# A change to a kernel

A Trainium2 kernel in raw Bass. Each change is traced through the code before it is run; then its result is given, and at the end why.

## The inputs

From the reference program:

~~~python
kernel_name = 'mk_macaron_d2_jaxref_r8_bc55f7'
~~~

The reference program's inputs, by name, type and shape:

~~~text
L0_attn_x: float32 [8, 512, 128]
L0_attn_Wq: float32 [1024, 128]
L0_attn_Wk: float32 [1024, 128]
L0_attn_Wv: float32 [1024, 128]
L0_attn_Wo: float32 [128, 1024]
L0_attn_bo: float32 [128]
L0_ffn_w_gate: float32 [352, 128]
L0_ffn_w_up: float32 [352, 128]
L0_ffn_w_down: float32 [128, 352]
L1_attn_w_qkv: float32 [6, 128, 384]
L1_attn_w_out: float32 [6, 128, 128]
L1_attn_b_out: float32 [6, 128]
L1_attn_gamma: float32 [6, 128]
L1_attn_beta: float32 [6, 128]
L1_ffn_Wg: float32 [8, 128]
L1_ffn_W1: float32 [8, 256, 128]
L1_ffn_W2: float32 [8, 256, 128]
L1_ffn_W3: float32 [8, 128, 256]
~~~

## The kernel

This version passes the check below. Parts that the changes do not touch are left out, as marked.

~~~python
from contextlib import ExitStack
import concourse.bass as bass
from concourse import mybir
F32 = mybir.dt.float32
I32 = mybir.dt.int32
F16 = mybir.dt.float16
BF16 = mybir.dt.bfloat16
ALU = mybir.AluOpType
ACT = mybir.ActivationFunctionType
AX = mybir.AxisListType
ds = bass.ds
P = 128
NB = 8
TPB = 4
SEQ = TPB * P
NT = NB * TPB
HEADS, DH = 16, 64
# ... lines 18 to 21 left out
BLK = 16
E = 8
EH = 256
DEPTH = 6
REGION = NT * P + P
NTILES = 2 * NT + 8
DUMP = NTILES * P
ROW = 144
LN_EPS = 1e-5
SM_EPS = 1e-10
W_ATTN = 64.0
# ... lines 33 to 39 left out
    def __init__(self, eng, sem, base=0):
        self.eng, self.sem, self.base, self.n = eng, sem, base, 0
    def link(self, ins):
        self.n += 1
        ins.then_inc(self.sem, 1)
        self.eng.wait_ge(self.sem, self.base + self.n)
LN_LINKS = 15
FP4_LINKS = 8
def ln_stats(nc, ch, src, w, summed=False):
# ... lines 49 to 54 left out
    var, y, s, mean, gap = (w[x][:, 0:n] for x in ("var", "rstd", "tmp", "mean", "gap"))
    v.tensor_tensor(mean, even[:, :, 1], odd[:, :, 1], ALU.add)
    v.tensor_tensor(gap, even[:, :, 1], odd[:, :, 1], ALU.subtract)
    ch.link(v.scalar_tensor_tensor(out=s, in0=even[:, :, 2], scalar=P * LN_EPS, in1=odd[:, :, 2], op0=ALU.add, op1=ALU.add))
    v.tensor_scalar(mean, mean, 0.5, None, ALU.mult)
    ch.link(v.scalar_tensor_tensor(out=gap, in0=gap, scalar=0.25, in1=gap, op0=ALU.mult, op1=ALU.mult))
    ch.link(v.scalar_tensor_tensor(out=var, in0=s, scalar=1.0 / P, in1=gap, op0=ALU.mult, op1=ALU.add))
# ... lines 62 to 64 left out
        ch.link(v.scalar_tensor_tensor(out=s, in0=s, scalar=-0.5, in1=var, op0=ALU.mult, op1=ALU.mult))
        ch.link(v.scalar_tensor_tensor(out=y, in0=s, scalar=1.5, in1=y, op0=ALU.add, op1=ALU.mult))
def ln_rstd_on_pool(nc, ch, w):
    p = nc.gpsimd
    even, odd = w["stats"][:, :, 0:3], w["stats"][:, :, 3:6]
    var, y, s, mean, gap = (w[x][:] for x in ("var", "rstd", "tmp", "mean", "gap"))
# ... lines 71 to 83 left out
        last = p.tensor_tensor(y, y, s, ALU.mult)
        ch.link(last)
def ln_apply(nc, src, dst, w, first=0):
    for t in range(src.shape[1]):
        c = slice(first + t, first + t + 1)
        last = nc.vector.tensor_scalar(dst[:, t, :], src[:, t, :], w["mean"][:, c], w["rstd"][:, c], ALU.subtract, ALU.mult)
    return last
def layer_norm(nc, ch, src, dst, w, summed=False):
    ln_stats(nc, ch, src, w, summed)
    ch.link(ln_apply(nc, src, dst, w))
def fp4_grid(nc, ch, src, q, scale, w):
# ... lines 95 to 99 left out
    wide = lambda a: a.unsqueeze(2).to_broadcast([P, nb, BLK])
    ch.link(nc.vector.tensor_reduce(amax, blk(src), AX.X, ALU.max, apply_absolute_value=True))
# ... lines 102 to 120 left out
    ch.link(nc.vector.scalar_tensor_tensor(out=ratio, in0=square, scalar=FLOOR, in1=ratio, op0=ALU.add, op1=ALU.add))
# ... lines 122 to 126 left out
def ln_scratch(sb, tag, n=TPB):
    return {"stats": sb(f"{tag}_stats", [P, n, 6]), **{x: sb(f"{tag}_{x}", [P, n]) for x in ("mean", "gap", "var", "rstd", "tmp")}}
GATE_BATCHES = 2
GATE_TILES = GATE_BATCHES * TPB
GATE_CHUNKS = NT // GATE_TILES
def gate_store(s, split_weights):
    wide = [P, GATE_TILES, E]
    store = {n: s.sb(f"gate_{n}", wide) for n in ("rest", "key", "is1", "is2", "at1", "at2", "place")}
    store.update({n: s.sb(f"gate_{n}", [P, GATE_TILES]) for n in ("v1", "v2", "k1", "ex", "p1", "shift")})
    store["chosen"] = [s.sb(f"gate_chosen{i}", wide, F16) for i in range(2)]
    store["xTb"] = [split_weights[:, i, :] for i in range(2)]
    store["logits"] = s.sb("gate_logits", [P, NT, E])
    store["before"], store["here"] = s.sb("gate_before", [P, GATE_CHUNKS + 1, E], F16), s.sb("gate_here", [P, E])
# ... lines 140 to 145 stand in the diff
    return slice(c * GATE_TILES, (c + 1) * GATE_TILES)
def gate_constants(nc, pool, gate, rows, first, last):
    p = nc.gpsimd
    p.memset(gate["earlier"][:], 1.0)
    p.memset(gate["ones"][:], 1.0)
    p.memset(gate["before"][:, 0, :], 0.0)
    for k in range(2):
        p.memset(rows[k][:, :, P:ROW], 0.0)
# ... lines 154 to 157 left out
                    pattern=[[1, P]], channel_multiplier=-1)
# ... lines 159 to 167 stand in the diff
    ch.link(nc.gpsimd.tensor_tensor(gate["shift"][:], w["mean"][:], w["rstd"][:], ALU.mult))
# ... lines 169 to 177 stand in the diff
    return last
def gate_logits(nc, mem, out, b):
    for t in range(TPB):
        last = nc.tensor.matmul(out[:, t * E:(t + 1) * E], mem["gate"]["xTb"][b % 2][:, t * P:(t + 1) * P], mem["wgT"][:], start=True,
                                stop=True)
    return last
def gate_pick(nc, ch, mem, src, value, onehot):
    v, gate = nc.vector, mem["gate"]
    wide = [P, GATE_TILES, E]
    bc = lambda a: a.unsqueeze(2).to_broadcast(wide)
# ... lines 188 to 192 left out
def gate_first_choice(nc, ch, mem, lg):
    gate_pick(nc, ch, mem, lg, mem["gate"]["v1"], mem["gate"]["is1"])
def gate_second_choice(nc, ch, mem, lg):
    v, gate = nc.vector, mem["gate"]
    ch.link(v.scalar_tensor_tensor(out=gate["rest"][:], in0=gate["is1"][:], scalar=-3e38, in1=lg, op0=ALU.mult, op1=ALU.add))
    gate_pick(nc, ch, mem, gate["rest"][:], gate["v2"], gate["is2"])
    return v.tensor_tensor(gate["v2"][:], gate["v2"][:], gate["v1"][:], ALU.subtract)
def gate_chosen(nc, gate, c):
    return nc.vector.tensor_tensor(gate["chosen"][c % 2][:], gate["is1"][:], gate["is2"][:], ALU.add)
def gate_count(nc, ch, gate, c):
    ch.link(nc.vector.tensor_reduce(gate["here"][:], gate["chosen"][c % 2][:].rearrange("p t e -> p e t"), AX.X, ALU.add))
    return nc.vector.tensor_tensor(gate["before"][:, c + 1, :], gate["before"][:, c, :], gate["here"][:], ALU.add)
def gate_weights(nc, ch, gate, rows, c):
    v, own = nc.vector, gate_rows(c)
    ch.link(v.tensor_scalar(gate["p1"][:], gate["ex"][:], 1.0, None, ALU.add))
    ch.link(v.reciprocal(rows[0][:, own, P + 1:P + 2].rearrange("p t o -> p (t o)"), gate["p1"][:]))
    v.tensor_tensor(rows[1][:, own, P + 1], gate["ex"][:], rows[0][:, own, P + 1], ALU.mult)
def gate_places(nc, gate, out, c):
    sel, n = gate["chosen"][c % 2], GATE_TILES * E
    nc.tensor.matmul(out[:, 0:n], gate["earlier"][:], sel[:].rearrange("p t e -> p (t e)"), start=True, stop=False, skip_group_check=True)
    nc.tensor.matmul(out[:, 0:n].rearrange("p (t e) -> p t e", e=E), gate["ones"][:],
                     gate["before"][:, c, :].unsqueeze(1).to_broadcast([P, GATE_TILES, E]), start=False, stop=False, skip_group_check=True)
    for t in range(GATE_TILES - 1):
        later = GATE_TILES - 1 - t
        last = nc.tensor.matmul(out[:, (t + 1) * E:n].rearrange("p (t e) -> p t e", e=E), gate["ones"][:],
                                sel[:, t, :].unsqueeze(1).to_broadcast([P, later, E]), start=False, stop=(t == GATE_TILES - 2),
                                skip_group_check=True)
    return last
def gate_slots(nc, ch, gate, ranks, c):
    v = nc.vector
    wide = [P, GATE_TILES, E]
    ch.link(v.tensor_tensor(gate["place"][:], ranks.rearrange("p (t e) -> p t e", e=E),
                            gate["step"][:, 0:E].unsqueeze(1).to_broadcast(wide), ALU.add))
    v.tensor_tensor(gate["at1"][:], gate["is1"][:], gate["place"][:], ALU.mult)
    ch.link(v.tensor_tensor(gate["at2"][:], gate["is2"][:], gate["place"][:], ALU.mult))
    v.tensor_reduce(gate["slot_f"][:, 0, :], gate["at1"][:], AX.X, ALU.add)
    ch.link(v.tensor_reduce(gate["slot_f"][:, 1, :], gate["at2"][:], AX.X, ALU.add))
    return v.tensor_copy(gate["slot"][:, :, gate_rows(c)], gate["slot_f"][:])
class Scope:
    def __init__(self, nc, ctx, tag):
        self.nc, self.ctx, self.tag, self.sems = nc, ctx, tag, []
    def sb(self, name, shape, dt=F32):
        return self.ctx.enter_context(self.nc.sbuf_tensor(f"{self.tag}_{name}", shape, dt))
    def bank(self, name, n=1):
        shape = [P, 512] if n == 1 else [P, n, 512]
        return self.ctx.enter_context(self.nc.psum_tensor(f"{self.tag}_{name}", shape, F32))
    def sem(self, name):
        self.sems.append(self.ctx.enter_context(self.nc.semaphore(f"{self.tag}_{name}")))
        return self.sems[-1]
def clear_spent(sp, mem):
    for sem in mem["spent"]:
        sp.sem_clear(sem)
def load_stage(nc, mem, dram):
    with ExitStack() as ctx:
# ... lines 247 to 255 left out
        zeroed, loaded, chain, q_done, dq_done, turned = (
            s.sem(n) for n in ("zeroed", "loaded", "chain", "q_done", "dq_done", "turned"))
        REST = INTER - 2 * P
        with nc.Block() as block:
# ... lines 260 to 282 left out
            def _(pool):
                ident = mem["ident"]
                nc.gpsimd.memset(ident[:], 0.0).then_inc(dq_done, 1)
# ... lines 286 to 294 left out
            def _(dve):
# ... lines 296 to 302 left out
                nc.vector.sem_inc(q_done, 1)
                fp4_grid(nc, ch, wd[:], q_d[:], sc_d[:], w)
                nc.vector.sem_inc(q_done, 1)
# ... lines 306 to 313 left out
                        last = nc.tensor.transpose(banks[i][:, j * P:(j + 1) * P], src[:, j * P:(j + 1) * P], mem["ident"][:])
                    last.then_inc(turned, 1)
        mem["spent"] = s.sems
def ffn_stage(nc, mem, tag, splits=(), w_loaded=None, dram=None, ahead=None, gate=None):
    UT = 2
    SIZES = (2, 4, 4, 4, 2)
    FIRST = (0, 2, 6, 10, 14)
    GROUPS = len(SIZES)
# ... lines 322 to 326 left out
    halves_before = [sum(halves[:g]) for g in range(GROUPS)]
# ... lines 328 to 336 left out
    with ExitStack() as ctx:
# ... lines 338 to 340 left out
        shift = s.sb("shift", [P, NT])
        called = s.sb("called", [P, 1])
# ... lines 343 to 355 left out
        hq = [s.sb(f"hq{i}", [P, UT, INTER_PAD]) for i in range(2)]
        hqT = [s.sb(f"hqT{i}", [P, UT, INTER_PAD]) for i in range(2)]
        gated, up, turn_h = (s.bank(n, UT) for n in ("gate", "up", "turn_h"))
        turn_x, down = s.bank("turn_x"), s.bank("down")
        (chain, known, centred, xn_done, xr_done, xs_done, xg_done, xq_done, x_turned, xqT_ready) = (s.sem(n) for n in (
            "chain", "known", "centred", "xn_done", "xr_done", "xs_done", "xg_done", "xq_done", "x_turned", "xqT_ready"))
        (gu_done, silu_done, h_done, hr_done, hs_done, hg_done, hq_done, h_turned, hqT_ready, down_done, added, padded, w_scaled,
         w_hi) = (s.sem(n) for n in ("gu_done", "silu_done", "h_done", "hr_done", "hs_done", "hg_done", "hq_done", "h_turned",
                                     "hqT_ready", "down_done", "added", "padded", "w_scaled", "w_hi"))
# ... lines 365 to 375 stand in the diff
                clear_spent(sp, mem)
                if dram is None:
                    return
                sp.dma_start(mem["w12T"][:, :, 0:EH], dram["w1T"]).then_inc(mem["moe_w_loaded"], 16)
                sp.dma_start(mem["w12T"][:, :, EH:2 * EH], dram["w2T"]).then_inc(mem["moe_w_loaded"], 16)
                sp.dma_start(mem["w3T"][:], dram["w3T"].rearrange("e (j p) d -> p e j d", p=P)).then_inc(mem["moe_w_loaded"], 16)
                sp.dma_start(mem["wgT"][:], dram["wgT"]).then_inc(mem["moe_w_loaded"], 16)
# ... lines 383 to 387 left out
                sp.dma_start(mem["boutb"][:], dram["b_out"].to_broadcast([P, DEPTH, P])).then_inc(mem["l1_w_loaded"], 16)
            @block.vector
            def _(dve):
# ... lines 391 to 419 left out
                def stats(first, last):
                    dve.wait_ge(added, last)
                    for t in range(first * UT, last * UT):
                        done = v.bn_stats(mem["x_stats"][:, t, :], mem["x"][:, t, :])
                    return done
                ln_stats(nc, ch, mem["x"][:], lnw, True)
                v.tensor_scalar(shift[:], lnw["mean"][:], -1.0, None, ALU.mult).then_inc(known, 1)
# ... lines 427 to 436 left out
                counted = 0
                for n in range(UNITS):
# ... lines 439 to 441 left out
                    v.sem_inc(h_done, 1)
# ... lines 443 to 450 left out
                    elif n in ratio_at:
# ... lines 452 to 463 stand in the diff
                    add(n)
# ... lines 465 to 483 stand in the diff
                nc.gpsimd.memset(hq[1][:, :, INTER:INTER_PAD], 0.0).then_inc(padded, 1)
                def x_rescale(g, j):
                    pool.wait_ge(xg_done, g + 1 - READY)
                    if g > READY:
                        pool.wait_ge(x_turned, halves_before[g])
# ... lines 489 to 494 left out
                gate_chain = Chain(pool, gate_links)
                if gate:
                    gate_constants(nc, pool, gate, rows, gate_first, gate_set)
                for n in range(UNITS):
# ... lines 499 to 507 left out
                    nc.gpsimd.tensor_tensor(
                        hq[i][:, :, 0:INTER].rearrange("p t (b k) -> p t b k", k=BLK),
# ... lines 510 to 519 stand in the diff
                        pool.wait_ge(w_hi, k + 1)
                        nc.gpsimd.tensor_tensor(lo, src, hi, ALU.subtract)
            @block.scalar
            def _(act):
                def silu_gate(n):
                    act.wait_ge(gu_done, n + 1)
                    nc.scalar.activation(silu[:], gated[:, :, 0:INTER], ACT.Silu).then_inc(silu_done, 1)
                def h_squares(n):
                    act.wait_ge(hr_done, n + 1)
                    nc.scalar.activation(h_square[:], h_ratio[:], ACT.Square, scale=CURVE).then_inc(hs_done, 1)
                def x_squares(g):
                    act.wait_ge(xr_done, g + 1 - READY)
                    n = SIZES[g] * UT * P
                    nc.scalar.activation(x_square[:, 0:n], x_ratio[:, 0:n], ACT.Square, scale=CURVE).then_inc(xs_done, 1)
                def h_out(n):
                    act.wait_ge(h_turned, n + 1)
                    nc.scalar.copy(hqT[n % 2][:], turn_h[:, :, 0:INTER_PAD]).then_inc(hqT_ready, 1)
                def x_out(g, j):
                    act.wait_ge(x_turned, halves_before[g] + j + 1)
                    nc.scalar.copy(xqT[g % 2][:, j * HALF:(j + 1) * HALF], turn_x[:]).then_inc(xqT_ready, 1)
                def norm(g, first, last):
# ... lines 541 to 543 left out
                    for k in range(first, min(last, 2 * n)):
                        c = start + k % n
                        if k < n:
                            done = nc.scalar.activation(xn[:, k, :], mem["x"][:, c, :], ACT.Identity, bias=shift[:, c:c + 1])
                            if k == n - 1:
                                done.then_inc(centred, 1)
                                act.wait_ge(centred, g - 1)
                        else:
                            done = nc.scalar.activation(xn[:, k - n, :], xn[:, k - n, :], ACT.Identity, scale=lnw["rstd"][:, c:c + 1])
                            if k == 2 * n - 1:
                                done.then_inc(xn_done, 1)
# ... lines 555 to 566 left out
                for n in range(UNITS):
# ... lines 568 to 585 left out
                    if 0 <= k < len(splits):
                        src, hi, lo, scale = splits[k]
                        if phase == 0:
                            if k == 0:
                                act.wait_ge(*w_loaded)
                            nc.scalar.mul(src, src, scale).then_inc(w_scaled, 1)
# ... lines 592 to 610 stand in the diff
            def _(pe):
                def gate_up(n):
                    g = group_of[n]
                    u = n - FIRST[g]
                    if u % 2 == 0:
                        pe.wait_ge(xqT_ready, halves_before[g] + u // 2 + 1)
                    for t in range(UT):
                        lhs = xqT[g % 2][:, (u * UT + t) * P:(u * UT + t + 1) * P]
# ... lines 619 to 621 left out
                def turn(g, j):
                    if g < READY:
                        pe.wait_ge(mem["ahead_done"], 3)
                    else:
# ... lines 626 to 631 stand in the diff
                    last.then_inc(x_turned, 1)
                def turn_units(n):
# ... lines 634 to 637 left out
                    for t in range(UT):
                        for j in range(3):
                            last = nc.tensor.transpose(turn_h[:, t, j * P:(j + 1) * P], hq[i][:, t, j * P:(j + 1) * P],
                                                       mem["ident"][:])
                    last.then_inc(h_turned, 1)
                def way_down(n):
# ... lines 644 to 646 left out
                    for t in range(UT):
                        for j in range(3):
# ... lines 649 to 654 stand in the diff
                for n in range(UNITS):
                    if n + 1 < UNITS:
                        pe.wait_ge(h_done, n + 1)
                        gate_up(n + 1)
                    if n:
# ... lines 660 to 686 stand in the diff
        s = Scope(nc, ctx, tag)
        lnw = ln_scratch(s.sb, "ln", NT)
        if summed:
            lnw["stats"] = mem["x_stats"]
# ... lines 691 to 693 left out
        shift = s.sb("shift", [P, NT])
        chain, known, xn_dve, xn_act, t_done, x_hi, x_lo = (s.sem(n) for n in (
            "chain", "known", "xn_dve", "xn_act", "t_done", "x_hi", "x_lo"))
        cols = lambda b: slice(b * SEQ, (b + 1) * SEQ)
        with nc.Block() as block:
# ... lines 699 to 724 left out
            def _(act):
                def high(b):
                    act.wait_ge(t_done, b + 1)
                    nc.scalar.copy(mem["xT"][:, 0, cols(b)], turned[b % RING][:]).then_inc(x_hi, 1)
                act.wait_ge(known, 1)
                for b in range(NB):
                    if b >= RING:
                        act.wait_ge(t_done, b - RING + 1)
                    for t in (1, 3):
                        c = b * TPB + t
                        last = nc.scalar.activation(xn[b % RING][:, t, :], mem["x"][:, c, :], ACT.Identity, bias=shift[:, c:c + 1],
                                                    scale=lnw["rstd"][:, c:c + 1])
# ... lines 737 to 748 left out
                        last = nc.tensor.transpose(turned[b % RING][:, t * P:(t + 1) * P], xn[b % RING][:, t, :], mem["ident"][:])
                    last.then_inc(t_done, 1)
        mem["spent"] = s.sems
def attn_stage(nc, mem, tag, splits=(), ahead=None):
    with ExitStack() as ctx:
# ... lines 754 to 758 left out
        QUAD = P // 4
# ... lines 760 to 771 left out
        ones = mem["spare"][:, 0:QUAD]
# ... lines 773 to 784 left out
        pv, sums, proj, out = (s.bank(n) for n in ("pv", "sums", "proj", "out"))
# ... lines 786 to 797 left out
        with nc.Block() as block:
# ... lines 799 to 812 left out
            def _(pool):
# ... lines 814 to 818 left out
                for g in range(PAIRS_ALL):
# ... lines 820 to 822 left out
                    for kt in range(1, TPB):
                        for head in range(2):
                            acc = psum[g % 2][:, head, :]
                            before = pT[g % 2][:, head, 0, :] if kt == 1 else acc
# ... lines 827 to 829 left out
                            done = nc.gpsimd.tensor_tensor(acc, before, pT[g % 2][:, head, kt, :], ALU.add)
# ... lines 831 to 836 left out
                    if phase == 0 and 0 <= k < len(splits):
                        src, hi, lo, scale = splits[k]
# ... lines 839 to 935 left out
                nc.vector.tensor_tensor(own[:], mem["ident"][:, 0:TPB], mem["ident"][:, DH:DH + TPB], ALU.add)\
# ... lines 937 to 962 left out
            def _(act):
# ... lines 964 to 995 left out
                def early(g):
# ... lines 997 to 1007 left out
                    if b is not None:
                        act.wait_ge(early_centred, b + 1)
                        for t in range(TPB):
                            c = b * TPB + t
                            done = nc.scalar.activation(early_xn[:, t, :], early_xn[:, t, :], ACT.Identity, scale=early_ln["rstd"][:, c:c + 1])
# ... lines 1013 to 1046 left out
            def _(pe):
                XY = [(0, 0), (0, 1), (1, 0)]
                def scores(g, qt):
# ... lines 1050 to 1053 left out
                    for head in range(2):
                        rows = halves[head]
# ... lines 1056 to 1063 left out
                    nc.tensor.transpose(max_bank, nmax[:], mem["ident"][:]).then_inc(m_done, 1)
                def scores_turned(g, kt):
# ... lines 1066 to 1069 left out
                    for n, (k_of, q_of) in enumerate(((high_of, high_of), (high_of, low_of), (low_of, high_of))):
                        for head in range(2):
                            if n == 0 and (g or kt):
                                pe.wait_ge(exp_done, 8 * g + 2 * kt + head - 1)
                            rows = halves[head]
                            nc.tensor.matmul(turned[head][:], k_of[1][k][rows, tile], q_of[0][k][rows, :], start=(n == 0), stop=False)
                def less_maximum(g, kt):
                    if kt == 0:
                        pe.wait_ge(m_out, g + 1)
                    for head in range(2):
                        rows = halves[head]
# ... lines 1081 to 1142 left out
                for g in PERIODS:
                    for kt in range(TPB):
# ... lines 1145 to 1166 left out
                        elif kt == 3:
                            if live(g - 1):
                                values(g - 1, 3)
                            if live(g):
                                project(g, 2)
# ... lines 1172 to 1181 stand in the diff
    DESTS = 5
    GROUPS = NTILES // TPB
    PAIRS_ALL = NTILES // 2
    with ExitStack() as ctx:
        s = Scope(nc, ctx, tag)
        lnw = ln_scratch(s.sb, "ln", NT)
        if summed:
# ... lines 1189 to 1195 stand in the diff
        reach, first = s.sb("reach", [1, NTILES, E]), s.sb("first", [1, NTILES, E])
        of, since, cap = s.sb("of", [1, NTILES]), s.sb("since", [1, NTILES]), s.sb("cap", [1, 1])
        tile_expert, tile_row = s.sb("tile_expert", [1, NTILES], I32), s.sb("tile_row", [1, NTILES], I32)
        xin = [s.sb(f"xin{i}", [P, TPB, ROW]) for i in range(RING)]
        x16 = [s.sb(f"x16_{i}", [P, 2, SEQ], F16) for i in range(2)]
# ... lines 1201 to 1211 left out
        (chain, consts, xn_done, t_done, x_out, l_done, l_out, copied, gap_done, ex_done, sel_done, rank_done, slot_done,
         summed_up, counted, count_out, padded, scattered) = (s.sem(n) for n in (
             "chain", "consts", "xn_done", "t_done", "x_out", "l_done", "l_out", "copied", "gap_done", "ex_done",
             "sel_done", "rank_done", "slot_done", "summed_up", "counted", "count_out", "padded", "scattered"))
        x_turned, x_hi, x_lo, hid_done, silu_done, g_done, g_turned, g_hi, g_lo, y_done, y_half, y_out, dest_done, added, both = (
            s.sem(n) for n in ("x_turned", "x_hi", "x_lo", "hid_done", "silu_done", "g_done", "g_turned", "g_hi", "g_lo",
                               "y_done", "y_half", "y_out", "dest_done", "added", "both"))
        x_in = [s.sem(f"x_in{i}") for i in range(RING)]
        scat = [s.sem(f"scat{i}") for i in range(YS)]
        y_loaded = [s.sem(f"y_loaded{b}") for b in range(NB)]
        dram_rows, dram_y = mem["dram_rows"], mem["dram_y"]
# ... lines 1223 to 1225 left out
        with nc.Block() as block:
            @block.sync
            def _(sp):
                clear_spent(sp, mem)
                sp.wait_ge(count_out, 1)
                for e in range(E):
                    n = sp.value_load(count_i[0:1, e:e + 1], min_val=0, max_val=NT * P)
                    sp.dma_start(dram_rows[ds(n + e * REGION, P), :], pad[:]).then_inc(padded, 16)
                n = sp.value_load(count_i[0:1, E - 1:E], min_val=0, max_val=NT * P)
                sp.dma_start(dram_rows[ds(n + ((E - 1) * REGION + P), P), :], pad[:]).then_inc(padded, 16)
                def rows_of(n):
                    _, found = nc.values_load_multi_w_load_instructions(tile_row[0:1, n * TPB:(n + 1) * TPB], engines=[mybir.EngineType.SP],
                                                                        min_val=0, max_val=E * REGION, skip_runtime_bounds_check_because="the table is made on the chip within these bounds")
# ... lines 1239 to 1245 stand in the diff
                        sp.wait_ge(x_turned, n - RING + 1)
                        sp.wait_ge(dest_done, n - RING + 1)
                    found = ahead.pop(0)
                    for t in range(TPB):
                        sp.dma_start(xin[n % RING][:, t, :], dram_rows[ds(found[t], P), :]).then_inc(x_in[n % RING], 16)
                    if n + 2 < GROUPS:
                        ahead.append(rows_of(n + 2))
# ... lines 1253 to 1255 left out
                for b in range(NB):
                    for k in range(2):
                        sp.dma_start(rows[k][:, tiles(b), 0:P], by_token[:, b, k, :, :]).then_inc(y_loaded[b], 16)
# ... lines 1259 to 1263 left out
            @block.gpsimd
            def _(pool):
# ... lines 1266 to 1274 stand in the diff
                nc.gpsimd.memset(pad[:], 0.0)
                nc.gpsimd.iota(dump[:], pattern=[[P, NTILES]], base=0, channel_multiplier=1).then_inc(consts, 1)
                for c in range(DONE, CHUNKS):
                    pool.wait_ge(slot_done, c - DONE + 1)
                    pool.wait_ge(copied, CB * (c - DONE + 1))
                    send(c)
# ... lines 1281 to 1287 left out
            def _(dve):
                ch = Chain(dve, chain)
                v = nc.vector
                def gate_of(c):
# ... lines 1292 to 1294 left out
                    gate_second_choice(nc, ch, mem, logits[:, gate_rows(c), :]).then_inc(gap_done, 1)
                    if n >= 2:
                        dve.wait_ge(rank_done, n - 1)
                    gate_chosen(nc, gate, c).then_inc(sel_done, 1)
                    dve.wait_ge(sel_done, n + 1)
                    gate_count(nc, ch, gate, c).then_inc(summed_up, 1)
# ... lines 1301 to 1303 left out
                    gate_slots(nc, ch, gate, rank_bank[c % 2][:, 0:GATE_TILES * E], c).then_inc(slot_done, 1)
# ... lines 1305 to 1340 left out
                dve.wait_ge(counted, 1)
# ... lines 1342 to 1465 left out
                        last = nc.tensor.transpose(xb[:, t * P:(t + 1) * P], xin[n % RING][:, t, 0:P], mem["ident"][:])
# ... lines 1467 to 1531 left out
                        last = nc.tensor.matmul(whole, mem["ident"][:], rows[k][:, tiles(b), 0:P], start=(k == 0), stop=(k == 1))
                    last.then_inc(both, 1)
        mem["spent"] = s.sems
def linear_attn_stage(nc, mem, tag):
    with ExitStack() as ctx:
# ... lines 1537 to 1560 left out
        gate, rows = mem["gate"], mem["rows"]
# ... lines 1562 to 1565 left out
        with nc.Block() as block:
# ... lines 1567 to 1639 left out
            def _(pool):
# ... lines 1641 to 1663 left out
                for b in range(GATE_BATCHES):
                    normed = rows[0][:, batch(b), 0:P]
                    wide = lambda n: gate["ln"][n][:, batch(b)].unsqueeze(2).to_broadcast([P, TPB, P])
                    links.link(nc.gpsimd.tensor_tensor(normed, mem["x"][:, batch(b), :], wide("mean"), ALU.subtract))
                    nc.gpsimd.tensor_tensor(normed, normed, wide("rstd"), ALU.mult).then_inc(gate_xn, 1)
            @block.scalar
            def _(act):
                act.wait_ge(mem["l1_w_loaded"], 16 * 6)
                for s in SLOTS:
# ... lines 1673 to 1675 left out
                    if live(s + 1):
                        l = (s + 1) // NB
                        act.wait_ge(th_done, s + 2)
                        nc.scalar.activation(hT[(s + 1) % 6][:], th[:], ACT.Identity, bias=mem["betaT"][:, l:l + 1],
                                             scale=mem["gammaT"][:, l:l + 1]).then_inc(hT_done, 1)
# ... lines 1681 to 1709 left out
            def _(pe):
                mm = nc.tensor.matmul
                pe.wait_ge(mem["l1_w_loaded"], 16 * 6)
                for s in SLOTS:
# ... lines 1714 to 1724 left out
                            last = nc.tensor.transpose(th[:, tiles[t]], xn[(s + 1) % 4][:, t, :], mem["ident"][:])
# ... lines 1726 to 1744 left out
                            last = nc.tensor.transpose(etb[:, tiles[t]], eq[(s - 1) % 2][:, tiles[t]], mem["ident"][:])
# ... lines 1746 to 1752 left out
                    if STEPS + 1 <= s < STEPS + 3:
                        b = s - STEPS - 1
                        pe.wait_ge(gate_xn, b + 1)
                        pe.wait_ge(hT_done, STEPS)
                        pe.wait_ge(eq_done, STEPS)
                        gate_turn(nc, mem, (th, qb[0])[b], b).then_inc(gate_t, 1)
# ... lines 1759 to 1765 left out
                pe.wait_ge(gate_x, GATE_BATCHES)
                gate_logits(nc, mem, qb[1], 0)
                gate_logits(nc, mem, qb[1][:, TPB * E:], 1).then_inc(gate_l, 1)
                pe.wait_ge(ek_done, STEPS)
                pe.wait_ge(gate_sel, 1)
                gate_places(nc, gate, kb, 0).then_inc(gate_rank, 1)
# ... lines 1772 to 1785 left out
def macaron_kernel(nc, dram, out, stages):
    with ExitStack() as ctx:
        s = Scope(nc, ctx, "m")
        row_store = [s.sb("rows0", [P, NT, ROW]), s.sb("rows1", [P, 6 * HEADS * DH])]
        first_use = row_store[0][:].rearrange("p t c -> p (t c)")
        mem = {
            "x": s.sb("x", [P, NT, P]), "ident": s.sb("ident", [P, P]),
            "rank": s.sb("rank", [P, E]), "x_stats": s.sb("x_stats", [P, NT, 6]),
            "wguT": s.sb("wguT", [P, 2 * INTER]), "wdT": s.sb("wdT", [P, INTER_PAD]),
            "woT": s.sb("woT", [P, PAIRS, P]), "wo16": s.sb("wo16", [P, 2, PAIRS, P], F16), "bo": s.sb("bo", [P, P]),
            "w12T": s.sb("w12T", [P, E, 2 * EH]), "w12_16": s.sb("w12_16", [P, 2, E, 2 * EH], F16),
# ... lines 1797 to 1803 stand in the diff
            "w_attn": row_store[1][:, 0:3 * HEADS * DH].rearrange("p (i n) -> p i n", i=3),
            "w_attn16": row_store[1][:, 3 * HEADS * DH:].bitcast(F16).rearrange("p (i a n) -> p i a n", i=3, a=2),
            "spare": first_use[:, NT * P:],
            "rows": [row_store[0][:], row_store[1][:, 0:NT * ROW].rearrange("p (t c) -> p t c", c=ROW)],
            "dram_rows": nc.dram_tensor("by_expert", [E * REGION + P, ROW], F32, kind="Internal").ap(),
            "dram_y_all": nc.dram_tensor("by_token", [DUMP + 2 * NT * P, P], F32, kind="Internal").ap(),
        }
        mem["dram_y"] = mem["dram_y_all"][DUMP:DUMP + 2 * NT * P, :]
# ... lines 1812 to 1819 left out
        def second_ffn():
            mem["gate"] = gate_store(s, mem["w12T"])
            ffn_stage(nc, mem, "f1", ahead=mem["ahead"], gate=mem["gate"])
        run = {
# ... lines 1824 to 1830 stand in the diff
        }
        for name in stages:
            run[name]()
STAGES = ("load", "ffn0", "norm0", "attn", "ffn1", "moe0", "lin", "moe1", "finish")
# ... lines 1835 to 1859 left out
~~~

## The check

Each version is built for the chip and then run in the instruction-level simulator with its race detector on. The run must end, and the outputs must be finite and agree with the reference within bounds. A version can fail by a data race, a semaphore race, a deadlock, NaN or inf, wrong values, a read of memory that it has not written, or a refusal by the build. The simulator fills memory that was never written with NaN and refuses most reads of bytes that still belong to an earlier tile. The race detector takes semaphore waits and drains, with what follows from them, as order. Queue order serves between TensorE's matmuls and transposes, except in the row-tile case below; on another engine it does not order a compute instruction's write after an earlier compute instruction's read, whatever the distance. It also counts as data races, when nothing orders them, two engines on one PSUM bank and 32-partition quadrant, reads included; two matmuls from different row tiles of one tiling mode into one bank and quadrant; and two Pool instructions in which different Q7 cores both read or both write the same 16 partitions, the cores being counted from each operand's start partition. A wait on an engine's compute instruction covers its earlier compute instructions. Most reads of SBUF or PSUM bytes last written under another tensor's name are refused, padding included.

## Change 1, to the kernel above

~~~diff
--- before.py
+++ after.py
@@ -140,6 +140,8 @@
     store["slot"], store["slot_f"] = s.sb("gate_slot", [P, 2, NT], I32), s.sb("gate_slot_f", [P, 2, GATE_TILES])
     store["earlier"], store["ones"] = s.sb("gate_earlier", [P, P], F16), s.sb("gate_ones", [P, P], F16)
     store["step_i"], store["step"] = s.sb("gate_step_i", [P, E + NTILES], I32), s.sb("gate_step", [P, E + NTILES])
+    store["at"] = s.sb("gate_at", [P, 2, GATE_TILES, E])
+    store["four"], store["two"] = s.sb("gate_four", [P, 2, GATE_TILES, 4]), s.sb("gate_two", [P, 2, GATE_TILES, 2])
     store["ln"] = ln_scratch(s.sb, "gate_ln", GATE_TILES)
     return store
 def gate_rows(c):
@@ -159,9 +161,9 @@
     for k in range(2):
         p.iota(rows[k].bitcast(I32)[:, :, P:P + 1], pattern=[[P, NT], [1, 1]], base=DUMP + k * NT * P, channel_multiplier=1)
     p.tensor_copy(gate["step"][:], gate["step_i"][:]).then_inc(last, 1)
-def gate_rstd(nc, ch, gate, x_stats):
+def gate_rstd(nc, ch, gate, x_stats, c=0):
     w = dict(gate["ln"])
-    w["stats"] = x_stats[:, gate_rows(0), :]
+    w["stats"] = x_stats[:, gate_rows(c), :]
     ln_rstd_on_pool(nc, ch, w)
 def gate_shift(nc, ch, gate):
     w = gate["ln"]
@@ -169,9 +171,30 @@
     return nc.gpsimd.tensor_scalar(gate["shift"][:], gate["shift"][:], -1.0, 0.0, ALU.mult, ALU.add)
 def gate_norm(nc, gate, x, rows, b):
     for t in range(b * TPB, (b + 1) * TPB):
-        last = nc.scalar.activation(rows[0][:, t, 0:P], x[:, t, :], ACT.Identity, bias=gate["shift"][:, t:t + 1],
-                                    scale=gate["ln"]["rstd"][:, t:t + 1])
+        c = t % GATE_TILES
+        last = nc.scalar.activation(rows[0][:, t, 0:P], x[:, t, :], ACT.Identity, bias=gate["shift"][:, c:c + 1],
+                                    scale=gate["ln"]["rstd"][:, c:c + 1])
     return last
+def fold_on_pool(nc, ch, src, wide, narrow, out, op):
+    p = nc.gpsimd
+    ch.link(p.tensor_tensor(wide, src[..., 0:4], src[..., 4:8], op))
+    ch.link(p.tensor_tensor(narrow, wide[..., 0:2], wide[..., 2:4], op))
+    return p.tensor_tensor(out, narrow[..., 0:1], narrow[..., 1:2], op)
+def pool_count(nc, ch, gate, c):
+    by_expert = gate["chosen"][c % 2][:].rearrange("p t e -> p e t")
+    ch.link(fold_on_pool(nc, ch, by_expert, gate["four"][:, 0], gate["two"][:, 0], gate["here"][:].unsqueeze(2), ALU.add))
+    return nc.gpsimd.tensor_tensor(gate["before"][:, c + 1, :], gate["before"][:, c, :], gate["here"][:], ALU.add)
+def pool_slots(nc, ch, gate, c):
+    p = nc.gpsimd
+    wide = [P, GATE_TILES, E]
+    ch.link(p.tensor_tensor(gate["place"][:], gate["place"][:], gate["step"][:, 0:E].unsqueeze(1).to_broadcast(wide), ALU.add))
+    p.tensor_tensor(gate["at"][:, 0], gate["is1"][:], gate["place"][:], ALU.mult)
+    ch.link(p.tensor_tensor(gate["at"][:, 1], gate["is2"][:], gate["place"][:], ALU.mult))
+    ch.link(fold_on_pool(nc, ch, gate["at"], gate["four"][:], gate["two"][:], gate["slot_f"][:].unsqueeze(3), ALU.add))
+    return p.tensor_copy(gate["slot"][:, :, gate_rows(c)], gate["slot_f"][:])
+def send_row(nc, mem, t, k):
+    return nc.gpsimd.indirect_dma_start(mem["dram_rows"], bass.IndirectOffsetOnAxis(mem["gate"]["slot"][:, k, t:t + 1], 0),
+                                        mem["rows"][k][:, t, :], None)
 def gate_turn(nc, mem, out, b):
     for t in range(TPB):
         last = nc.tensor.transpose(out[:, t * P:(t + 1) * P], mem["rows"][0][:, b * TPB + t, 0:P], mem["ident"][:])
@@ -365,11 +388,16 @@
         (gate_first, gate_set, gate_links, gate_stats, gate_known, gate_xn, gate_t, gate_x, gate_l, gate_gap, gate_ex,
          gate_sel, gate_sum, gate_rank) = (s.sem(f"gate_{n}") for n in (
              "first", "set", "links", "stats", "known", "xn", "t", "x", "l", "gap", "ex", "sel", "sum", "rank"))
+        own_out, own_gap, own_ex, own_sel, own_sum, own_rank, own_ranked, own_weights, own_slots = (s.sem(f"own_{n}") for n in (
+            "out", "gap", "ex", "sel", "sum", "rank", "ranked", "weights", "slots"))
         rows = mem["rows"]
         turned_logits = turn_x[:, 0:GATE_TILES * E].rearrange("p (t e) -> p t e", e=E)
-        STATS_AT = 8
-        NORM_AT = 10
-        TURN_AT = FIRST[GROUPS - 1] - 1
+        STATS_AT = (8, 12)
+        NORM_AT = {9: 0, 10: 1, 13: 2, 14: 3}
+        TURN_AT = {10: 0, 11: 1, 14: 2, 15: 3}
+        CHOOSE_AT, SLOTS_AT = 12, 13
+        SEND_AT = {SLOTS_AT + 1: range(0, 4), SLOTS_AT + 2: range(4, 2 * GATE_TILES)}
+        ranks_bank = turn_x[:, SEQ // 2:SEQ // 2 + GATE_TILES * E]
         with nc.Block() as block:
             @block.sync
             def _(sp):
@@ -452,12 +480,24 @@
                         x_ratios(ratio_at[n])
                     elif n in rounded_at:
                         x_round(rounded_at[n])
-                    elif gate and n == STATS_AT:
-                        stats(counted, GATE_TILES // UT).then_inc(gate_stats, 1)
-                        counted = GATE_TILES // UT
+                    elif gate and n in STATS_AT:
+                        upto = (STATS_AT.index(n) + 1) * (GATE_TILES // UT)
+                        stats(counted, upto).then_inc(gate_stats, 1)
+                        counted = upto
                     elif n >= 4:
                         stats(counted, min(counted + 2, n - 3))
                         counted = min(counted + 2, n - 3)
+                    if gate and n == CHOOSE_AT:
+                        lg = gate["logits"][:, gate_rows(0), :]
+                        dve.wait_ge(own_out, 1)
+                        gate_first_choice(nc, ch, mem, lg)
+                        gate_second_choice(nc, ch, mem, lg).then_inc(own_gap, 1)
+                        gate_chosen(nc, gate, 0).then_inc(own_sel, 1)
+                    elif gate and n == SLOTS_AT + 1:
+                        dve.wait_ge(own_ex, 1)
+                        dve.wait_ge(gate_set, 1)
+                        gate_weights(nc, ch, gate, rows, 0)
+                        v.sem_inc(own_weights, 1)
                     dve.wait_ge(hs_done, n + 1)
                     fp4_round(nc, ch, h_ratio[:], h_square[:], hg[i][:]).then_inc(hg_done, 1)
                 for n in range(UNITS - 3, UNITS):
@@ -465,19 +505,20 @@
                     stats(counted, n + 1)
                     counted = n + 1
                     if gate and n == UNITS - 3:
-                        dve.wait_ge(gate_l, 1)
+                        dve.wait_ge(gate_l, 2)
+                        dve.wait_ge(own_slots, 1)
                         gate_first_choice(nc, ch, mem, turned_logits)
                     elif gate and n == UNITS - 2:
                         gate_second_choice(nc, ch, mem, turned_logits).then_inc(gate_gap, 1)
-                        gate_chosen(nc, gate, 0).then_inc(gate_sel, 1)
-                        dve.wait_ge(gate_sel, 1)
-                        gate_count(nc, ch, gate, 0).then_inc(gate_sum, 1)
+                        gate_chosen(nc, gate, 1).then_inc(gate_sel, 1)
                 if gate:
+                    dve.wait_ge(gate_sel, 1)
+                    dve.wait_ge(own_sum, 1)
+                    gate_count(nc, ch, gate, 1).then_inc(gate_sum, 1)
                     dve.wait_ge(gate_ex, 1)
-                    dve.wait_ge(gate_set, 1)
-                    gate_weights(nc, ch, gate, rows, 0)
+                    gate_weights(nc, ch, gate, rows, 1)
                     dve.wait_ge(gate_rank, 1)
-                    gate_slots(nc, ch, gate, turn_x[:, SEQ // 2:SEQ // 2 + GATE_TILES * E], 0)
+                    gate_slots(nc, ch, gate, turn_x[:, SEQ // 2:SEQ // 2 + GATE_TILES * E], 1)
             @block.gpsimd
             def _(pool):
                 nc.gpsimd.memset(hq[0][:, :, INTER:INTER_PAD], 0.0).then_inc(padded, 1)
@@ -510,10 +551,26 @@
                         hg[i][:].rearrange("p (t b k) -> p t b k", t=UT, k=BLK),
                         hsc[i][:].rearrange("p (t b) -> p t b", t=UT).unsqueeze(3)
                         .to_broadcast([P, UT, INTER // BLK, BLK]), ALU.mult).then_inc(hq_done, 1)
-                    if gate and n == STATS_AT:
+                    if gate and n == STATS_AT[0]:
                         pool.wait_ge(gate_stats, 1)
                         gate_rstd(nc, gate_chain, gate, mem["x_stats"])
                         gate_shift(nc, gate_chain, gate).then_inc(gate_known, 1)
+                    elif gate and n == STATS_AT[1]:
+                        pool.wait_ge(gate_stats, 2)
+                        pool.wait_ge(gate_xn, GATE_BATCHES)
+                        gate_rstd(nc, gate_chain, gate, mem["x_stats"], 1)
+                        gate_shift(nc, gate_chain, gate).then_inc(gate_known, 1)
+                    elif gate and n == SLOTS_AT:
+                        pool.wait_ge(own_sel, 1)
+                        pool_count(nc, gate_chain, gate, 0).then_inc(own_sum, 1)
+                        pool.wait_ge(own_ranked, 1)
+                        pool_slots(nc, gate_chain, gate, 0).then_inc(own_slots, 1)
+                    if gate and n in SEND_AT:
+                        pool.wait_ge(own_slots, 1)
+                        pool.wait_ge(own_weights, 1)
+                        pool.wait_ge(own_out, 2)
+                        for m in SEND_AT[n]:
+                            send_row(nc, mem, m // 2, m % 2).then_inc(mem["rows_sent"], 16)
                     k, phase = divmod(n - SPLITS_FROM, 2)
                     if phase == 1 and 0 <= k < len(splits):
                         src, hi, lo, scale = splits[k]
@@ -592,19 +649,30 @@
                         else:
                             act.wait_ge(w_scaled, k + 1)
                             nc.scalar.copy(hi, src).then_inc(w_hi, 1)
-                    if gate and NORM_AT <= n < NORM_AT + GATE_BATCHES:
-                        act.wait_ge(gate_known, 1)
+                    if gate and n in NORM_AT:
+                        act.wait_ge(gate_known, 1 + NORM_AT[n] // GATE_BATCHES)
                         act.wait_ge(gate_set, 1)
-                        gate_norm(nc, gate, mem["x"], rows, n - NORM_AT).then_inc(gate_xn, 1)
-                    if gate and n == NORM_AT + GATE_BATCHES:
+                        gate_norm(nc, gate, mem["x"], rows, NORM_AT[n]).then_inc(gate_xn, 1)
+                    if gate and n in TURN_AT:
+                        b = TURN_AT[n]
+                        act.wait_ge(gate_t, b + 1)
+                        nc.scalar.copy(gate["xTb"][b % 2][:], turn_x[:]).then_inc(gate_x, 1)
+                    if gate and n == CHOOSE_AT - 1:
+                        act.wait_ge(gate_l, 1)
+                        nc.scalar.copy(gate["logits"][:, gate_rows(0), :], turned_logits).then_inc(own_out, 1)
+                    elif gate and n == CHOOSE_AT:
                         act.wait_ge(gate_xn, GATE_BATCHES)
-                        nc.scalar.copy(rows[1][:, gate_rows(0), 0:P], rows[0][:, gate_rows(0), 0:P])
-                    if gate and TURN_AT <= n < TURN_AT + GATE_BATCHES:
-                        b = n - TURN_AT
-                        act.wait_ge(gate_t, b + 1)
-                        nc.scalar.copy(gate["xTb"][b][:], turn_x[:]).then_inc(gate_x, 1)
+                        nc.scalar.copy(rows[1][:, gate_rows(0), 0:P], rows[0][:, gate_rows(0), 0:P]).then_inc(own_out, 1)
+                        act.wait_ge(own_rank, 1)
+                        nc.scalar.copy(gate["place"][:], ranks_bank.rearrange("p (t e) -> p t e", e=E)).then_inc(own_ranked, 1)
+                    elif gate and n == SLOTS_AT:
+                        act.wait_ge(own_gap, 1)
+                        nc.scalar.activation(gate["ex"][:], gate["v2"][:], ACT.Exp).then_inc(own_ex, 1)
+                        nc.scalar.activation(called[:], mem["ident"][:, 0:1], ACT.Silu)
                 h_out(UNITS - 1)
                 if gate:
+                    act.wait_ge(gate_xn, 2 * GATE_BATCHES)
+                    nc.scalar.copy(rows[1][:, gate_rows(1), 0:P], rows[0][:, gate_rows(1), 0:P])
                     act.wait_ge(gate_gap, 1)
                     nc.scalar.activation(gate["ex"][:], gate["v2"][:], ACT.Exp).then_inc(gate_ex, 1)
             @block.tensor
@@ -626,6 +694,8 @@
                         pe.wait_ge(xq_done, made(g) + j + 1)
                     if halves_before[g] + j:
                         pe.wait_ge(xqT_ready, halves_before[g] + j)
+                    if gate and g == GROUPS - 1:
+                        pe.wait_ge(own_out, 1)
                     for t in range(GT // 2):
                         c = j * HALF + t * P
                         last = nc.tensor.transpose(turn_x[:, t * P:(t + 1) * P], xq_of(g)[:, c:c + P], mem["ident"][:])
@@ -649,6 +719,19 @@
                             last = nc.tensor.matmul(down[:, t * P:(t + 1) * P], hqT[n % 2][:, t, j * P:(j + 1) * P],
                                                     mem["wdT"][:, j * P:(j + 1) * P], start=(j == 0), stop=(j == 2))
                     last.then_inc(down_done, 1)
+                def gate_turned(b):
+                    pe.wait_ge(gate_xn, b + 1)
+                    pe.wait_ge(xqT_ready, halves_before[GROUPS - 1] + b // GATE_BATCHES)
+                    if b:
+                        pe.wait_ge(gate_x, b)
+                    if b == GATE_BATCHES:
+                        pe.wait_ge(own_ranked, 1)
+                    gate_turn(nc, mem, turn_x, b).then_inc(gate_t, 1)
+                def gate_product(c):
+                    pe.wait_ge(mem["moe_w_loaded"], 64)
+                    pe.wait_ge(gate_x, GATE_BATCHES * (c + 1))
+                    gate_logits(nc, mem, turn_x, 0)
+                    gate_logits(nc, mem, turn_x[:, TPB * E:], 1).then_inc(gate_l, 1)
                 pe.wait_ge(padded, 2)
                 turn(0, 0)
                 gate_up(0)
@@ -660,27 +743,26 @@
                         turn_units(n - 1)
                     for g, j in turns_at.get(n, ()):
                         turn(g, j)
-                    if gate and TURN_AT <= n < TURN_AT + GATE_BATCHES:
-                        b = n - TURN_AT
-                        pe.wait_ge(gate_xn, b + 1)
-                        pe.wait_ge(xqT_ready, halves_before[GROUPS - 1] + 1)
-                        if b:
-                            pe.wait_ge(gate_x, b)
-                        gate_turn(nc, mem, turn_x, b).then_inc(gate_t, 1)
+                    if gate and n in TURN_AT:
+                        gate_turned(TURN_AT[n])
                     if n >= 2:
                         way_down(n - 2)
+                    if gate and n == CHOOSE_AT - 1:
+                        gate_product(0)
+                    elif gate and n == CHOOSE_AT:
+                        pe.wait_ge(gate_set, 1)
+                        pe.wait_ge(own_sel, 1)
+                        pe.wait_ge(xqT_ready, halves_before[GROUPS - 1] + 1)
+                        gate_places(nc, gate, ranks_bank, 0).then_inc(own_rank, 1)
                 if gate:
-                    pe.wait_ge(mem["moe_w_loaded"], 64)
-                    pe.wait_ge(gate_x, GATE_BATCHES)
-                    gate_logits(nc, mem, turn_x, 0)
-                    gate_logits(nc, mem, turn_x[:, TPB * E:], 1).then_inc(gate_l, 1)
+                    gate_product(1)
                 way_down(UNITS - 2)
                 turn_units(UNITS - 1)
                 way_down(UNITS - 1)
                 if gate:
-                    pe.wait_ge(gate_set, 1)
                     pe.wait_ge(gate_sel, 1)
-                    gate_places(nc, gate, turn_x[:, SEQ // 2:], 0).then_inc(gate_rank, 1)
+                    pe.wait_ge(own_sum, 1)
+                    gate_places(nc, gate, turn_x[:, SEQ // 2:], 1).then_inc(gate_rank, 1)
         mem["spent"] = s.sems
 def norm_stage(nc, mem, tag, summed=False):
     with ExitStack() as ctx:
@@ -1172,10 +1254,10 @@
                             if live(g + 1):
                                 max_turned(g + 1)
         mem["spent"] = s.sems
-def expert_stage(nc, mem, tag, out=None, summed=False, sums=False):
+def expert_stage(nc, mem, tag, out=None, summed=False, sums=False, done=1, sent=0):
     CB = GATE_BATCHES
     CHUNKS = GATE_CHUNKS
-    DONE = 1
+    DONE = done
     FIRST_B = DONE * CB
     RING = 3
     YS = 4
@@ -1189,7 +1271,7 @@
             lnw["stats"] = mem["x_stats"]
         rows = mem["rows"]
         gate = mem["gate"]
-        xTb, logits, slot, ones, before, step = (gate[n] for n in ("xTb", "logits", "slot", "ones", "before", "step"))
+        xTb, logits, ones, before, step = (gate[n] for n in ("xTb", "logits", "ones", "before", "step"))
         pad = s.sb("pad", [P, ROW])
         count_i = s.sb("count_i", [1, E], I32)
         need, start = s.sb("need", [1, 2 * E]), [s.sb(f"start{i}", [1, 2 * E]) for i in range(2)]
@@ -1239,7 +1321,9 @@
                     return found
                 ahead = [rows_of(0), rows_of(1)]
                 sp.wait_ge(padded, 16 * (E + 1))
-                sp.wait_ge(scattered, 16 * 2 * NT)
+                sp.wait_ge(scattered, 16 * 2 * (NT - sent * GATE_TILES))
+                if sent:
+                    sp.wait_ge(mem["rows_sent"], 16 * 2 * sent * GATE_TILES)
                 for n in range(GROUPS):
                     if n >= RING:
                         sp.wait_ge(g_done, TPB * (n - RING + 1))
@@ -1266,9 +1350,9 @@
                 def send(c):
                     for t in range(c * GATE_TILES, (c + 1) * GATE_TILES):
                         for k in range(2):
-                            nc.gpsimd.indirect_dma_start(dram_rows, bass.IndirectOffsetOnAxis(slot[:, k, t:t + 1], 0), rows[k][:, t, :],
-                                                         None).then_inc(scattered, 16)
-                send(0)
+                            send_row(nc, mem, t, k).then_inc(scattered, 16)
+                for c in range(sent, DONE):
+                    send(c)
                 nc.gpsimd.memset(need[:, E:2 * E], 0.0)
                 nc.gpsimd.memset(start[0][:, 0:E], 0.0)
                 nc.gpsimd.memset(start[1][:, 0:E], 0.0)
@@ -1797,7 +1881,7 @@
             "w3_16": s.sb("w3_16", [P, E, EH // P, 2, P], F16), "w3T": s.sb("w3T", [P, E, EH // P, P]), "wgT": s.sb("wgT", [P, E]),
             "wqkv": s.sb("wqkv", [P, DEPTH, 3 * P]), "wv1T": s.sb("wv1T", [P, DEPTH, P]), "wout": s.sb("wout", [P, DEPTH, P]),
             "gammaT": s.sb("gammaT", [P, DEPTH]), "betaT": s.sb("betaT", [P, DEPTH]), "boutb": s.sb("boutb", [P, DEPTH, P]),
-            "ahead": s.sb("ahead", [P, 3 * SEQ]), "ahead_done": s.sem("ahead_done"),
+            "ahead": s.sb("ahead", [P, 3 * SEQ]), "ahead_done": s.sem("ahead_done"), "rows_sent": s.sem("rows_sent"),
             "x_loaded": s.sem("x_loaded"), "attn_w_loaded": s.sem("attn_w_loaded"), "moe_w_loaded": s.sem("moe_w_loaded"),
             "l1_w_loaded": s.sem("l1_w_loaded"), "stored": s.sem("stored"),
             "xT": first_use[:, 0:NT * P].bitcast(F16).rearrange("p (a n) -> p a n", a=2),
@@ -1824,7 +1908,7 @@
             "load": lambda: load_stage(nc, mem, dram),
             "ffn0": lambda: ffn_stage(nc, mem, "f0", attn_splits, (mem["attn_w_loaded"], 16 * 5), dram), "norm0": lambda: norm_stage(nc, mem, "n0", True),
             "attn": lambda: attn_stage(nc, mem, "at", moe_splits, mem["ahead"]), "ffn1": second_ffn,
-            "moe0": lambda: expert_stage(nc, mem, "m0", summed=True, sums=True),
+            "moe0": lambda: expert_stage(nc, mem, "m0", summed=True, sums=True, done=2, sent=1),
             "lin": lambda: linear_attn_stage(nc, mem, "la"),
             "moe1": lambda: expert_stage(nc, mem, "m1", out_tiles, summed=True), "finish": lambda: finish_stage(nc, mem),
             "store": lambda: store_stage(nc, mem, out_tiles),
~~~

### Trace

1. The diff, hunk by hunk.
- gate_store: new SBUF `at` [P,2,8,8], `four` [P,2,8,4], `two` [P,2,8,2].
- gate_rstd takes a chunk `c`; gate_norm indexes `shift` and `rstd` by `t % GATE_TILES`.
- New Pool helpers fold_on_pool, pool_count, pool_slots, send_row.
- ffn_stage: nine `own_*` semaphores, schedule tables, `ranks_bank` = turn_x[:, 256:320].
- DVE loop: stats at n = 8, 12; choice of chunk 0 at n = 12; weights at n = 14. The tail handles chunk 1.
- Pool: rstd at 8, 12; count and slots at 13; sends at 14, 15 on `rows_sent`.
- ACT: norms at 9, 10, 13, 14; xTb copies at 10, 11, 14, 15; logits copy at 11; rows and place copies at 12; Exp and Silu at 13.
- PE: `own_out` wait in turn(4, j); gate_turned; gate_product(0) at 11; gate_places at 12.
- expert_stage: `done`, `sent`; split scatter wait; moe0 runs with done=2, sent=1.

2. Operands on Pool. pool_slots reads `gate["place"]`, which is SBUF, filled by the ACT copy from `ranks_bank`, so no PSUM operand reaches GpSimd. In `fold_on_pool(nc, ch, gate["at"], ...)`, `src` is the tensor handle sliced as `src[..., 0:4]`, shape [P,2,8,4], matching `four`; then [P,2,8,2] and [P,2,8,1] against `slot_f.unsqueeze(3)`. pool_count folds [P,E,8] to [P,8,4], [P,8,2], [P,8,1]. Shapes agree and all operands start at partition 0. Whether the builder accepts an ellipsis is not shown. The added space is (128+64+32)·4 = 896 bytes per partition; the total cannot be formed.

3. Availability of tiles. UNITS = 16, two tiles per unit. `upto` = 4 at n = 8 (tiles 0–7) and 8 at n = 12 (tiles 8–15). `stats` waits `added >= last`. The tail adds units 13, 14, 15, so the loop's add lags by three and 8 units are in by n = 12. If `counted` were already 8 at n = 12, `done` would be unbound. The plain branch caps it at n−3, which is 8 only at n = 11, and that depends on `ratio_at` and `rounded_at`, which are left out.

4. Bank turn_x, batches 0 and 1. PE n = 10 gate_turned(0) waits `xqT_ready >= halves_before[4]`, so every earlier x_out has read the bank. ACT n = 10 waits `gate_t >= 1` and copies. PE n = 11 waits `gate_x >= 1`. gate_product(0) waits `gate_x >= 2` before writing columns 0–63. ACT n = 11 waits `gate_l >= 1`, and its copy raises `own_out` to 1. turn(4, 0) waits on exactly that. If turn(4, 0) stood at n ≤ 10 on PE, this wait would block gate_product(0). `turns_at` is left out. The old TURN_AT = 13 with `halves_before + 1` allows n up to 13; the new gate_places at n = 12 waits for x_out(4, 0), so the turn must come at 12 and the x_out before ACT's `own_rank` wait. This rests on unseen lines.

5. Ranks and batches 2 and 3. gate_places(0) waits `xqT_ready >= halves_before[4] + 1`, after x_out(4, 0), itself after the logits copy. ACT waits `own_rank`, copies, raises `own_ranked`; gate_turned(2) waits for it. xTb[0] is rewritten at ACT n = 14 after `gate_t >= 3`, whose transposes follow gate_product(0) on PE, so the matmul read is covered. The bank passes between the engines one at a time.

6. Deadlock across n = 12–14. DVE n = 12 needs `own_out >= 1` (ACT n = 11). PE's `own_sel` wait sits at the end of its n = 12, after gate_up(13). ACT n = 12 ends on `own_rank`; DVE's `hs_done >= 13` comes after the choice, so `own_sel` does not depend on it. Pool n = 13 needs `own_sel` and `own_ranked`, both from n = 12. Pool n = 14 needs `own_weights` (DVE n = 14), which needs `own_ex` (ACT n = 13). No cycle appears in the printed lines.

7. `shift`, `rstd` reuse. Pool n = 12 waits `gate_xn >= 2` before overwriting them; ACT waits `gate_known >= 2` for b = 2, 3. Both directions are ordered.

8. `is1`, `is2`, `v2`, `place`. DVE tail waits `own_slots >= 1`, covering Pool's reads of `is1`, `is2`, `place`. `v2` is read by ACT's Exp at n = 13, and DVE n = 14 waits `own_ex` before the tail rewrites it. gate_chosen at n = 12 reads `is1`/`is2` on DVE, and the tail rewrites them after `own_slots`, which follows Pool's `own_sel` wait. `slot_f` is read by Pool's last copy, the one that raises `own_slots`.

9. `here` and `before`. Tail gate_count waits `own_sum >= 1`, covering Pool's write of `before[:, 1]` and read of `here`. PE's gate_places(1) waits `own_sum` too. Pool reads `before[:, 0]` and `step` after its own memset; `own_ranked` follows PE's `gate_set` wait, which covers `step`. For pool_count at n = 13, the chain links wait on later Pool instructions, which cover the earlier memset. `four` is rewritten in pool_slots after a link behind its last reader.

10. `gate["ex"]` between chunks. Does anything order the tail Exp after gate_weights(0)? Readers at DVE n = 14 are `tensor_scalar(p1, ex, ...)` and the unlinked `v.tensor_tensor(rows[1][:, own, P + 1], gate["ex"][:], ...)`. The tail Exp waits `gate_gap >= 1`, raised by a later DVE instruction, which covers them. `p1` is covered by later links as well.

11. `own_weights`. The last instruction of gate_weights writes `rows[1][:, 0:8, P+1]` and carries no link or increment. Next comes `v.sem_inc(own_weights, 1)`. Pool waits on it and issues DMAs reading `rows[1][:, t, :]`, m = 1 and 3 at n = 14. The Trainium skill, "PSUM — Partial Sum Buffer", states that an increment run by the sequencer waits only for dispatch of earlier instructions, not their completion. Other Pool waits at n = 14 include `own_slots`, `own_out >= 2` (ACT), and `hg_done` in left-out lines. That product reads `hg[i]` written by fp4_round, the `hg_done` raiser, so Pool must wait `hg_done >= 15` for it if its index is n. A wait on that DVE instruction covers gate_weights. The wait line (499–507) is left out, but UNITS iterations on both engines with `hg_done` raised once per n tie Pool's n to DVE's n. The suspicion closes through that data dependency.

12. Remaining row bytes. Column P comes from the iota and P+2.. from the memset in gate_constants, earlier on Pool and covered by links. `rows[0][:, :8, 0:P]` comes from gate_norm, covered by `own_out >= 2`, which also marks the rows[1] copy. The Silu into `called` reads `ident`; its other uses are left out.

13. expert_stage counts. With sent = 1, `scattered` gets chunks 1–3: 24 tiles · 2 · 16 = 768 = 16·2·(32−8). `rows_sent` gets 4 + 12 = 16 DMAs = 256 = 16·2·8. `chosen[c % 2]` parity and `before[:, 2]` are prepared. The pad DMAs write rows from count onward, disjoint from ranks below count. moe1 keeps done=1, sent=0: 1024.

14. Weighing. No printed line gives a certain fault. The riskiest access is the send of `rows[1]` behind a bare `sem_inc`, closed by Pool's dependency on `hg_done` for the same n. The placement of turn(4, 0) and ellipsis indexing rest on unseen code. The forecast is a pass.

Verdict before the run: it passes the check (chance of passing: 57 in 100).

### Result

The version passed the check. It also gave the right result on a Trainium2 chip.

## Why change 1 passed

A near version failed with a data race:

~~~text
PsumBankConflict: PSUM bank conflict (core 0): DVE READ(f1_down) and the earlier PE WRITE(f1_down) both use PSUM bank 7, partitions 0-31, and nothing orders them: the earlier instruction is PE instruction #5892 and engine DVE is only synchronized with PE instructions through #5883.
Prior Instruction I-16431 :  PE Matmult out=[dt.float32@f1_down_set+312:[[512, 128], [1, 8]]] in=[dt.float16@m_gate_chosen0_set+48:[[64, 128], [1, 8]], dt.float16@m_gate_ones_set:[[128, 128], [1, 128]]] start_tensor_calc=False stop_tensor_calc=True tile_size=(128, 128) tile_position=(0, 0)  update:S[f1_own_rank]++1
[cut]
~~~

From that version to this one:

~~~diff
--- before.py
+++ after.py
@@ -398,5 +398,5 @@
         CHOOSE_AT, SLOTS_AT = 12, 13
         SEND_AT = {SLOTS_AT + 1: range(0, 4), SLOTS_AT + 2: range(4, 2 * GATE_TILES)}
-        ranks_bank = down[:, UT * P:UT * P + GATE_TILES * E]
+        ranks_bank = turn_x[:, SEQ // 2:SEQ // 2 + GATE_TILES * E]
         with nc.Block() as block:
             @block.sync
@@ -725,4 +725,6 @@
                     if b:
                         pe.wait_ge(gate_x, b)
+                    if b == GATE_BATCHES:
+                        pe.wait_ge(own_ranked, 1)
                     gate_turn(nc, mem, turn_x, b).then_inc(gate_t, 1)
                 def gate_product(c):
@@ -751,5 +753,6 @@
                         pe.wait_ge(gate_set, 1)
                         pe.wait_ge(own_sel, 1)
-                        gate_places(nc, gate, down[:, UT * P:], 0).then_inc(own_rank, 1)
+                        pe.wait_ge(xqT_ready, halves_before[GROUPS - 1] + 1)
+                        gate_places(nc, gate, ranks_bank, 0).then_inc(own_rank, 1)
                 if gate:
                     gate_product(1)
~~~

The weakest place is the chunk 0 rank product, `gate_places(nc, gate, ranks_bank, 0)`, a new TensorE write into PSUM in mid-loop. The deciding rule, from the check and the Trainium skill, "PSUM — Partial Sum Buffer": two engines on one bank and quadrant collide even at disjoint columns.

The near version put the ranks in `down[:, UT * P:...]`, columns 256–319. The message names the last matmul of `gate_places` (offset 312 = 256 + 7·8, raising `f1_own_rank`) against a DVE read of `f1_down`, likely the left-out `add(n)`. That read waits only through PE #5883, not #5892. Message and skill agree.

This version keeps `down` to `way_down` and its reader, and hands `turn_x` from engine to engine:
- `pe.wait_ge(xqT_ready, halves_before[GROUPS - 1] + 1)` holds the product until `x_out` of the last group has read the bank, and ACT's earlier copies with it.
- `act.wait_ge(own_rank, 1)` holds the copy into `gate["place"]`.
- `pe.wait_ge(own_ranked, 1)` holds the third `gate_turn` until that copy ends.

DVE reads `turn_x` only after `dve.wait_ge(gate_l, 2)`. Removing any single wait was not run. The chip run gave right values once; the ordering rests on these waits.

The trace in hindsight. The forecast was right; step 5 decided it, naming the three waits around `ranks_bank`. Step 4 bounds the place of `turn(4, 0)` too loosely. At n = 11 its `own_out` wait would also block `gate_product(0)`, which PE issues later in that iteration. At n = 13 `gate_up(14)` comes before the turns and already waits for `x_out(4, 0)`, so n up to 13 was never allowed; only n = 12 serves, as the step concludes.

Step 14 ranked the bare `sem_inc` riskiest; the near version broke at the ranks bank.

Steps resting on left-out lines:
- 2: ellipsis indexing, space total.
- 3: `counted` at n = 12.
- 4: where `turn(4, 0)` sits.
- 6: no cycle, printed lines only.
- 11: a guessed `hg_done >= 15` wait.
- 12: `called`.

The result settles the build doubts of steps 2 and 3, shows no deadlock, and shows the detector found the sends ordered. Which line orders them is not shown.

To carry over. When a new matmul output is placed in spare columns of a live PSUM bank, list every other engine's access to that bank and find a wait before and after the new write. Disjoint columns do not separate two engines on one bank and quadrant.
